# A change to a kernel

A Trainium2 kernel in raw Bass. Each change is traced through the code before it is run; then its result is given, and at the end why.

## The inputs

From the reference program:

~~~python
kernel_name = 'mk_audio_tower_d1_tok_audfeat256_r4_e2b839'
~~~

The reference program's inputs, by name, type and shape:

~~~text
x: float32 [64, 1, 10240]
L0_tok_conv0_w: float32 [128, 1, 10]
L0_tok_conv0_b: float32 [128]
L0_tok_conv1_w: float32 [128, 128, 8]
L0_tok_conv1_b: float32 [128]
L0_tok_conv2_w: float32 [128, 128, 4]
L0_tok_conv2_b: float32 [128]
L0_tok_conv3_w: float32 [128, 128, 4]
L0_tok_conv3_b: float32 [128]
L0_tok_n0_w: float32 [128]
L0_tok_n0_b: float32 [128]
L0_tok_n1_w: float32 [128]
L0_tok_n1_b: float32 [128]
L0_tok_n2_w: float32 [128]
L0_tok_n2_b: float32 [128]
L0_tok_n3_w: float32 [128]
L0_tok_n3_b: float32 [128]
L0_tok_n4_w: float32 [128]
L0_tok_n4_b: float32 [128]
L0_tok_mlp_w1: float32 [128, 512]
L0_tok_mlp_b1: float32 [512]
L0_tok_mlp_w2: float32 [512, 512]
L0_tok_mlp_b2: float32 [512]
L0_tok_mlp_w3: float32 [512, 1]
L0_tok_mlp_b3: float32 [1]
L0_attn_Wq: float32 [64, 64]
L0_attn_bq: float32 [64]
L0_attn_Wk: float32 [64, 64]
L0_attn_bk: float32 [64]
L0_attn_Wv: float32 [64, 64]
L0_attn_bv: float32 [64]
L0_ffn_route_id: int32 [64]
L0_ffn_Wi: float32 [128, 64]
L0_ffn_bi: float32 [128]
L0_ffn_Wr: float32 [2, 16, 128, 128]
L0_ffn_br: float32 [2, 16, 128]
L0_ffn_Ws: float32 [2, 1, 128, 128]
L0_ffn_bs: float32 [2, 1, 128]
L0_ffn_Wo: float32 [64, 128]
L0_ffn_bo: float32 [64]
~~~

## The kernel

This version passes the check below. Parts that the changes do not touch are left out, as marked.

~~~python
import math
from contextlib import ExitStack
import concourse.bass as bass
from concourse import mybir
F32 = mybir.dt.float32
F32R = mybir.dt.float32r
BF16 = mybir.dt.bfloat16
I32 = mybir.dt.int32
ALU = mybir.AluOpType
ACT = mybir.ActivationFunctionType
AX = mybir.AxisListType
P = 128
B = 64
# ... lines 14 to 19 left out
GS = 4
NG = B // GS
# ... lines 22 to 24 left out
NSETS = B // SET
# ... lines 26 to 38 left out
DM = 512
KC = DM // P
LSTEP = 32
LROWS = LSTEP * (KC - 1) + 1
# ... lines 43 to 53 left out
def conv_tiles(g):
    return ([(1, s) for s in range(4)] if g < NG else []) + ([(3, 0)] if 0 <= g - 2 < NG else []) + \
        ([(2, 0), (2, 1)] if 0 <= g - 1 < NG else [])
def norm_tiles(g):
    return ([(2, 0), (2, 1)] if 0 <= g - 2 < NG else []) + \
        ([(1, s) for s in range(4)] if 0 <= g - 1 < NG else []) + ([(3, 0)] if 0 <= g - 3 < NG else [])
# ... lines 60 to 63 left out
LAST = NG + 2
# ... lines 65 to 70 left out
def convs_before(g):
    return before(g, conv_tiles, 2)
# ... lines 73 to 83 left out
def each_iteration(eng, step, before_last=None):
    for g in range(LAST + 1):
        if g == LAST and before_last:
# ... lines 87 to 90 left out
def has(g, what):
    if not isinstance(g, int):
        return True
    return {"conv1": g < NG, "conv2": 0 <= g - 1 < NG, "conv3": 0 <= g - 2 < NG, "next": g + 1 < NG,
            "batch": 0 <= g - 1 and g <= LAST}[what]
def tiles_of(g, tiles, full):
    return tiles(g) if isinstance(g, int) else full
BASE = (("F", [P, B * T3], F32), ("cols", [P, NCOLS], F32), ("ident", [P, P], F32),
        ("bc", [P, 3], F32))
BOTH_FIRST = (("W1", [P, 2, DM], F32R), ("raw", [P, (KC + 1) * DM], F32), ("wc1", [P, 2, 8, P], F32R),
# ... lines 101 to 120 left out
TAIL_EARLY_SECOND = (("wx", [P, 2, NE, EW], F32), ("wsh", [P, 2, EW], F32), ("wattn", [P, 3, P], F32),
                     ("bv", [P, 2, P], F32), ("bo", [P, D], F32), ("wi", [P, P], F32), ("wo", [P, D], F32),
                     ("LG", [B, KC, T3], F32), ("csT", [P, B, 2], F32), ("WM", [P, SLOTS, GS, D], F32),
                     ("FT", [P, W, GS, P], F32), ("st", [P, SLOTS, 3, GS, 6], F32), ("mv", [P, SLOTS, 3, GS, 2], F32),
                     ("sd", [P, SLOTS, 3, 2, GS], F32), ("Xn", [P, SLOTS, 2, P], F32), ("H0", [P, SLOTS, GS, D], F32),
                     ("Xa", [P, SLOTS, 2, GS, D], F32), ("imp", [B, T3], F32), ("impn", [B, T3], F32),
                     ("ones", [B, T3], F32), ("steps_between", [P, GS, 2, D], F32), ("cs_less_n", [P, 2 * GS, D + 1], F32),
                     ("cs", [B, T3 + 1], F32), ("isum", [B, 2], F32), ("iota", [P, D + 1], F32), ("route", [1, B], I32),
                     ("b3", [B, 1], F32), ("power", [P, GS], F32))
def row_bytes(table):
    return sum(math.prod(shape[1:]) * (2 if dt == BF16 else 4) for _, shape, dt in table)
def buffers(nc, base):
    sb = {}
    def lay(at, table):
        for name, shape, dt in table:
            sb[name] = at.enter_context(nc.sbuf_tensor(name, shape, dt))
# ... lines 137 to 163 left out
def pull(steps, n):
    for _ in range(n):
        next(steps, None)
# ... lines 167 to 217 left out
class Signals:
    def __init__(self, nc, ctx):
# ... lines 220 to 228 left out
        self.w2_high = sem("w2_high")
# ... lines 230 to 254 left out
        self.mlp_in = sem("mlp_in")
        self.psetup = sem("psetup")
        self.r_in = [sem(f"r_in{i}") for i in range(RSLOTS)]
        self.conv0_done = sem("conv0_done")
# ... lines 259 to 264 left out
        self.y_done = sem("y_done")
# ... lines 266 to 322 left out
def convolutions(nc, a, sb, s, bank):
# ... lines 324 to 333 left out
    ones_out, wsetup, mlp_in, psetup, r_in, conv0_done = s.ones_out, s.wsetup, s.mlp_in, s.psetup, s.r_in, s.conv0_done
    h0_high, h0_low, h0_pads, conv1_done, conv2_done = s.h0_high, s.h0_low, s.h0_pads, s.conv1_done, s.conv2_done
    conv3_done, y_done, var_done, vs_done, iv_done = s.conv3_done, s.y_done, s.var_done, s.vs_done, s.iv_done
    rs_done, roots_out, wide_in, n_done, relu_done = s.rs_done, s.roots_out, s.wide_in, s.n_done, s.relu_done
    ah_done, al_done, a_pads = s.ah_done, s.al_done, s.a_pads
    raw1, raw2 = raw_weights(sb["raw"])
    W2, z_gelu = second_weights(R), s.z_gelu
    scratch = nc.dram_tensor("scratch", (2 * NTAP, B * T0), F32, kind="Internal").ap()
# ... lines 342 to 346 left out
        at = square_of(tile, par)
# ... lines 348 to 364 left out
    def sync(sp):
# ... lines 366 to 400 left out
        def step(g, par):
# ... lines 402 to 408 left out
            if g == NSETS * SET_GROUPS - SET_GROUPS:
                rows_stored(sp, NSETS - 1)
                for dst, name in ((raw1, "mlp1"), (raw2, "mlp2")):
                    sp.dma_start(dst, a[name]).then_inc(mlp_in, 16)
            rows(0)
            if has(g, "batch"):
# ... lines 415 to 425 left out
    def gpsimd(pool):
        nc.gpsimd.memset(R[:, :, :].bitcast(F32), 1.0).then_inc(ones_out, 1)
        pool.wait_ge(ones_out, 1)
        def low(m):
            pool.wait_ge(high_ready, m + 1)
            at = row_slot(m)
            nc.gpsimd.tensor_tensor(at[:, 1, :], ps[:, m % 3, :], at[:, 0, :].bitcast(F32), ALU.subtract).then_inc(low_ready, 1)
        for m in range(NTAP):
            low(m)
        def load(clip):
            slot = clip % RSLOTS
            if clip % SET == 0:
                rows_stored(pool, clip // SET)
            if clip >= RSLOTS:
                pool.wait_ge(conv0_done, 4 * (clip - RSLOTS) + 4)
            src = scratch[:, clip * T0:(clip + 1) * T0]
            pool.dma_start(R[0:2 * NTAP, slot, :], src).then_inc(r_in[slot], 16)
            pool.dma_start(R[2 * NTAP:TAPROWS, slot, :], src[0:NTAP, :]).then_inc(r_in[slot], 16)
        for clip in range(RSLOTS):
            load(clip)
        def borders0(clip, slot):
            first = (clip + RSLOTS) % SET == 0
            if clip + RSLOTS < B and not first:
                load(clip + RSLOTS)
            waits_behind(pool, x_in, 16, (h0_low, clip * 4 + 4), (conv1_done, clip - 1))
            t = A0[:, slot]
            for (r, c), (r1, c1) in (((2, 0), (2, 1)), ((3, 0), (1, 1)), ((0, T1 + 1), (2, T1)), ((1, T1 + 1), (1, T1))):
                nc.gpsimd.tensor_copy(t[:, :, r, c:c + 1], t[:, :, r1, c1:c1 + 1].bitcast(F32))\
                    .then_inc(h0_pads, 1)
            if clip + RSLOTS < B and first:
                load(clip + RSLOTS)
        def borders(g, n, tile):
            level, s = tile
            if level == 3:
                return
            waits_behind(pool, x_in, 16, (al_done, splits_before(g) + n + 1))
            buf, w, c = (A1, T2, slice(s, s + 1)) if level == 1 else (A2, T3, slice(2 * s, 2 * s + 2))
            nc.gpsimd.tensor_copy(buf[:, :, 1, c, 0:1], buf[:, :, 1, c, 1:2].bitcast(F32)).then_inc(a_pads, 1)
            nc.gpsimd.tensor_copy(buf[:, :, 0, c, w + 1:w + 2], buf[:, :, 0, c, w:w + 1].bitcast(F32))\
                .then_inc(a_pads, 1)
        borders0(0, 0)
        def step(g, par):
            norms = tiles_of(g, norm_tiles, FULLN)
            for m in rows_at(g, 0):
                low(m)
            if has(g, "conv1"):
                for t in range(3):
# ... lines 473 to 478 stand in the diff
                low(m)
            if has(g, "next"):
                borders0(g * 4 + 4, 0)
        each_iteration(pool, step)
    def scalar(act, ahead_steps):
        last = TAPROWS
        for dst, src in ((cols[:, :], a["cols"]), (ident[:, :], a["ident"]),
                         (w0[0:last + 1], a["w0"][0:last + 1]), (w0[last + 1:RROWS], a["w0"][last:last + 1]),
                         (w0k[0:last + 1], a["w0k"][0:last + 1]), (w0k[last + 1:RROWS], a["w0k"][last:last + 1])):
            act.dma_start(dst, src).then_inc(const_in, 16)
        act.wait_ge(gram_steps, 3)
        nc.scalar.activation(Gs[:, :], bank[5][0:NTAP, 0:NTAP], ACT.Copy).then_inc(gram_act, 1)
        act.wait_ge(tg_clear, 1)
        act.wait_ge(gram_act, 1)
        for t in range(1, BLK, 2):
            act.dma_start(TG[STR0 * t:STR0 * t + K0, t, :], Gs[0:K0, :]).then_inc(tg_in, 16)
        def turned_out(j):
            act.wait_ge(turned, j + 1)
            until(act, quad_done, j - 1)
            src = bank[j % 2] if j < NSTEP else bank[7]
            nc.scalar.activation(XT0[0:BW, j % 2, :], src[0:BW, 0:SBLK * P], ACT.Copy).then_inc(xt0_ready, 1)
        def high(m):
            act.wait_ge(scaled, m + 1)
            if row_times(m):
                act.wait_ge(row_out(m), 16 * row_times(m))
            nc.scalar.activation(row_slot(m)[:, 0, :], ps[:, m % 3, :], ACT.Copy).then_inc(high_ready, 1)
        def roots(group):
            act.wait_ge(inv_ready, group + 1)
            nc.scalar.activation(rstd0[:, :], var0[:, :], ACT.Sqrt).then_inc(rstd_ready, 1)
        for j in range(NSTEP):
            turned_out(j)
        roots(0)
        for m in range(NTAP):
            high(m)
        def relu0(clip, slot, r):
            act.wait_ge(conv0_done, clip * 4 + (r + 1))
            until(act, conv1_done, clip - 1)
            nc.scalar.activation(A0[:, slot, 0, r, 1:T1 + 1], P0[r][:, :], ACT.Relu).then_inc(h0_high, 1)
        def centre(g, par, n, tile):
            level, s = tile
            src = conv_bank(g, n)
            done, count = {1: (conv1_done, g * 4 + (s + 1)), 2: (conv2_done, (g - 1) * 2 + (s + 1)),
                           3: (conv3_done, g - 1)}[level]
            act.wait_ge(done, count)
            until(act, n_done, norms_before(g))
            bias = bc[:, level - 1:level]
            nc.scalar.activation(sums_of(par, tile), src[:, :], ACT.Identity, bias=bias)
            until(act, var_done, g - 1 if tile == (1, 0) else g)
            nc.scalar.activation(squares_of(par, tile), src[:, :], ACT.Square, bias=bias).then_inc(y_done, 1)
        def relu(g, par, n, tile):
            level, s = tile
            at = norms_before(g) + n
            slot = n % NRING
            act.wait_ge(n_done, at + 1)
            src = N[:, slot, :]
            if level == 3:
                dst = F[:, bass.ds((g - 3) * (GS * T3), GS * T3)]
            elif level == 1:
                src = src.rearrange("p (q r) -> p r q", r=2)
                dst = AF[:, slot, :].rearrange("p (r q) -> p r q", r=2)
            else:
                src = src.rearrange("p (s q r) -> p r s q", r=2, s=2)
                dst = AF[:, slot, :].rearrange("p (r s q) -> p r s q", r=2, s=2)
            if level != 3:
# ... lines 543 to 553 stand in the diff
            act.wait_ge(iv_done, g * 4)
            until(act, n_done, norms_before(g))
            nc.scalar.activation(rs[:, :], iv[:, :], ACT.Sqrt).then_inc(rs_done, 1)
        act.wait_ge(psetup, 1)
        for r in range(4):
            relu0(0, 0, r)
        def step(g, par):
            tiles = tiles_of(g, conv_tiles, FULL)
            norms = tiles_of(g, norm_tiles, FULLN)
            conv1 = has(g, "conv1")
            for m in rows_at(g, 0):
                high(m)
            if conv1:
                for t in range(3):
                    for r in range(4):
                        relu0(g * 4 + (t + 1), (t + 1) % 2, r)
                        if r == 1 and t == 1 and has(g, "batch"):
                            batch_roots(g)
                        if (t, r) in ((1, 0), (2, 1)):
                            for m in rows_at(g, t):
                                high(m)
                        if r == 2 and step_at(g, t):
                            turned_out(step_at(g, t))
                    if t == 1 and root_at(g):
                        roots(root_at(g))
                    if t == 2:
                        for m in rows_at(g, 3):
                            high(m)
                    centre(g, par, t, tiles[t])
            else:
                pull(ahead_steps, 3)
                batch_roots(g)
            relus = [lambda n=n: relu(g, par, n, norms[n]) for n in range(len(norms))]
# ... lines 587 to 604 stand in the diff
                order.insert(min(2, len(relus)), lambda: turned_out(step_at(g, 3)))
            for work in order:
                work()
            for m in rows_at(g, 4):
                high(m)
        each_iteration(act, step)
    def vector(dve, ahead_steps):
        count = [0]
        def chain(ins):
            count[0] += 1
            ins.then_inc(wsetup, 1)
            dve.wait_ge(wsetup, count[0])
        nc.vector.memset(onesC[:, :], 1.0 / P).then_inc(ones_set, 1)
        nc.vector.memset(XT0[ONES:ONES + 32, :, :], 1.0)
        nc.vector.memset(TG[:, :, :], 0.0).then_inc(tg_clear, 1)
        dve.wait_ge(c0_in, 16)
        dve.wait_ge(gram_steps, 1)
        nc.vector.tensor_tensor(c0c[:, :], c0[:, :], bank[4][:, 0:NTAP], ALU.subtract).then_inc(gram_steps, 1)
        dve.wait_ge(const_in, 96)
        chain(nc.vector.tensor_reduce(w0m[:, 0:1], w0[:, 0, :], AX.X, ALU.add))
        chain(nc.vector.tensor_scalar(w0m[:, 1:2], w0m[:, 0:1], w0k[:, 0:1], 1.0 / P, ALU.mult, ALU.mult))
        chain(nc.vector.tensor_scalar(w0t[:, 0, :], w0[:, 0, :], w0m[:, 1:2], None, ALU.subtract))
        chain(nc.vector.tensor_tensor(w0t[:, 0, :], w0t[:, 0, :], w0[:, 1, :], ALU.mult))
        chain(nc.vector.tensor_copy(w0p[:, :], w0t[:, 0, :]))
        chain(nc.vector.tensor_tensor(w0t[:, 1, :], w0t[:, 0, :], w0p[:, :].bitcast(F32), ALU.subtract))
        chain(nc.vector.tensor_reduce(part0[:, 0:1], ident[0:RROWS, 2 * NTAP:TAPROWS], AX.X, ALU.add))
        chain(nc.vector.tensor_tensor(part0[:, 1:2], part0[:, 0:1], ident[0:RROWS, RROWS - 1:RROWS], ALU.add))
        chain(nc.vector.tensor_scalar(part0[:, 2:3], part0[:, 1:2], -1.0, 1.0, ALU.mult, ALU.add))
        chain(nc.vector.tensor_scalar(w0t[:, 0, :], w0p[:, :].bitcast(F32), part0[:, 2:3], None, ALU.mult))
        chain(nc.vector.memset(W0[:, :].bitcast(F32), 0.0))
        chain(nc.vector.scalar_tensor_tensor(W0[0:RROWS, :], w0t[:, 1, :], part0[:, 1:2], w0t[:, 0, :], ALU.mult, ALU.add))
        def quadratic(j):
            i, d = j % NSTEP, j % 2
            dve.wait_ge(quad_done, j + 1)
            z = quad_bank(j)[:, 0:STEP_T * NTAP].rearrange("p (t k) -> p t k", k=NTAP)
            nc.vector.tensor_tensor(prod[:, d, :].rearrange("p (t k) -> p t k", k=K0), z[:, :, 0:K0],
                                    patches(xs, i), ALU.mult).then_inc(prod_done, 1)
            dve.wait_ge(prod_done, j + 1)
            nc.vector.tensor_reduce(red[:, d, :], prod[:, d, :].rearrange("p (t k) -> p t k", k=K0), AX.X,
                                    ALU.add).then_inc(red_done, 1)
            dve.wait_ge(red_done, j + 1)
            nc.vector.tensor_tensor(var0[:, i * STEP_T:(i + 1) * STEP_T], red[:, d, :], z[:, :, K0], ALU.add)\
                .then_inc(var_ready, 1)
        def scale(m):
# ... lines 649 to 669 left out
        pull(inverse(0), 2)
# ... lines 671 to 690 left out
        pull(split_taps(wc1, 0), 5)
# ... lines 692 to 709 left out
            dve.wait_ge(relu_done, at + 1)
            if level == 1:
                src = AF[:, slot, :].rearrange("p (r q) -> p r q", r=2)
                hi, lo = (A1[:, part, :, s, 1:T2 + 1] for part in range(2))
                until(dve, conv2_done, (g - 1) * 2)
            else:
                src = AF[:, slot, :].rearrange("p (r s q) -> p r s q", r=2, s=2)
                hi, lo = (A2[:, part, :, 2 * s:2 * s + 2, 1:T3 + 1] for part in range(2))
                until(dve, conv3_done, g - 2)
            nc.vector.tensor_copy(hi, src).then_inc(ah_done, 1)
            dve.wait_ge(ah_done, splits_before(g) + n + 1)
            nc.vector.tensor_tensor(lo, src, hi.bitcast(F32), ALU.subtract).then_inc(al_done, 1)
        for r in range(4):
            low0(0, 0, r)
        def step(g, par):
            norms = tiles_of(g, norm_tiles, FULLN)
            conv1 = has(g, "conv1")
            batch = has(g, "batch")
            between = iter(())
            if g == 0:
                between = split_taps(wc23, 8)
            elif batch:
                between = inverse_variances(g)
            for m in rows_at(g, 0):
                scale(m)
            if conv1:
                for r in range(4):
                    low0(g * 4 + 1, 1, r)
                    if not has(g, "next"):
                        if r < 2:
                            w1_part(r)
                        else:
                            pull(ahead_steps, 1)
                    if r >= 1:
                        pull(between, 1)
            pull(between, 5)
            for m in rows_at(g, 1):
                scale(m)
            inverses = inverse(root_at(g), (slice(0, CH // 2), slice(CH // 2, CH))) if root_at(g) else iter(())
            if conv1:
                for r in range(4):
                    low0(g * 4 + 2, 0, r)
                    if r == 0 and step_at(g, 0):
                        quadratic(step_at(g, 0))
# ... lines 754 to 760 stand in the diff
                    quadratic(step_at(g, 1))
                low0(g * 4 + 3, 1, 1)
                for m in rows_at(g, 2):
                    scale(m)
                low0(g * 4 + 3, 1, 2)
                low0(g * 4 + 3, 1, 3)
            for m in rows_at(g, 3):
                scale(m)
            for n in range(8):
                for part in NORM_ORDER[n]:
                    if part < len(norms):
                        normalise(g, par, part, norms[part])
                for part in SPLIT_ORDER[n]:
                    if part < len(norms):
                        split(g, par, part, norms[part])
                if n in (1, 4) and step_at(g, 2 + n // 4):
                    quadratic(step_at(g, 2 + n // 4))
                if n >= 4 and conv1:
                    if has(g, "next"):
                        low0(g * 4 + 4, 0, n - 4)
                    else:
                        w2_low_part(n - 4)
# ... lines 783 to 789 stand in the diff
            dve.wait_ge(vs_done, g)
            for part in range(4):
                c = slice(part * P, (part + 1) * P)
                nc.vector.reciprocal(iv[:, c], vs[:, c]).then_inc(iv_done, 1)
                yield
        def w1_part(part):
            dve.wait_ge(mlp_in, 32)
            if part == 0:
                nc.vector.tensor_copy(sb["W1"][:, 0], raw1).then_inc(s.w1_split, 1)
            else:
                dve.wait_ge(s.w1_split, 1)
                nc.vector.tensor_tensor(sb["W1"][:, 1], raw1, sb["W1"][:, 0].bitcast(F32), ALU.subtract).then_inc(s.w1_split, 1)
        def w2_low_part(k):
            dve.wait_ge(conv0_done, B * 4)
            dve.wait_ge(s.w2_high, k + 1)
            nc.vector.tensor_tensor(W2[:, 1, k, :], raw2[:, k, :], W2[:, 0, k, :].bitcast(F32), ALU.subtract)\
                .then_inc(s.w2_low, 1)
        each_iteration(dve, step)
    def tensor(pe, ahead_steps):
        pe.wait_ge(c0_in, 16)
        pe.wait_ge(ones_set, 1)
        nc.tensor.matmul(bank[4][:, 0:NTAP], onesC[:, :], c0[:, :], start=True, stop=True).then_inc(gram_steps, 1)
        pe.wait_ge(gram_steps, 2)
        nc.tensor.matmul(bank[5][0:NTAP, 0:NTAP], c0c[:, :], c0c[:, :], start=True, stop=True).then_inc(gram_steps, 1)
        pe.wait_ge(const_in, 96)
        nc.tensor.matmul(bank[4][:, 16:19], onesC[:, :], cols[:, CB:CB + 3], start=True, stop=True)\
            .then_inc(gram_steps, 1)
        pe.wait_ge(tg_in, 16 * (BLK + 1))
        def turn(j):
            i, d = j % NSTEP, j % 2
            pe.wait_ge(x_in, 16 * (j // NSTEP + 1))
            until(pe, *((xt0_ready, j - 1) if j < NSTEP else (var_ready, j)))
            dst = bank[d] if j < NSTEP else bank[7]
            o = i * STEP_T * STR0
            for t in range(SBLK):
                mm = nc.tensor.transpose(dst[0:BW, t * P:(t + 1) * P],
                                         xs[:, o + t * BLK * STR0:o + t * BLK * STR0 + BW], ident[:, :])
            mm.then_inc(turned, 1)
        def quad(j):
            pe.wait_ge(xt0_ready, j + 1)
            if j < NSTEP:
                until(pe, var_ready, j - 1)
            for t in range(SBLK):
                c = slice(t * BLK * NTAP, (t + 1) * BLK * NTAP)
                mm = nc.tensor.matmul(quad_bank(j)[:, c], XT0[0:BW + 1, j % 2, t * P:(t + 1) * P],
# ... lines 835 to 841 left out
        def conv0(clip, r, slot):
# ... lines 843 to 846 left out
            nc.tensor.matmul(P0[r][:, :], W0[:, :], R[:, slot, :].rearrange("p (e r q) -> p r e q", e=CHUNKS, r=4)[:, r], start=True, stop=True)\
                .then_inc(conv0_done, 1)
        def conv1(g, s, fill):
            clip = g * 4 + s
            until(pe, y_done, left_before(g, s))
# ... lines 852 to 869 left out
        def conv_small(g, level, s, fill, done):
# ... lines 871 to 875 left out
            until(pe, y_done, left_before(g, at))
# ... lines 877 to 894 left out
            conv_small(g, 2, s, fill, splits_before(g) + norms.index((1, 2 * s + 1)) + 1)
        def conv3(g, fill):
            norms = tiles_of(g, norm_tiles, FULLN)
            conv_small(g, 3, 0, fill, splits_before(g) + norms.index((2, 1)) + 1)
        def variances(g, par):
            tiles = tiles_of(g, conv_tiles, FULL)
            pe.wait_ge(y_done, convs_before(g + 1))
            until(pe, vs_done, g)
            begun = set()
            for tile in sorted(tiles, key=lambda t: lane_of(t)[1]):
                group, turn = lane_of(tile)
                last = tile == max((t for t in tiles if lane_of(t)[0] == group), key=lambda t: lane_of(t)[1])
                mm = nc.tensor.matmul(V[group * VROWS:(group + 1) * VROWS, :], selV[:, turn, :],
                                      squares_of(par, tile), start=group not in begun, stop=last)
                begun.add(group)
            mm.then_inc(var_done, 1)
        pe.wait_ge(psetup, 1)
        for r in range(4):
            conv0(0, r, 0)
        def step(g, par):
            tiles = tiles_of(g, conv_tiles, FULL)
            conv1_on = has(g, "conv1")
            def patch(r):
                if conv1_on and has(g, "next"):
                    conv0(g * 4 + 4, r, 0)
            def fills(s):
                f = {}
                if s == 0 and has(g, "batch"):
                    f[8] = lambda: variances(g - 1, 1 - par)
                if step_at(g, s):
                    f[14 if s < 3 else 22] = lambda: turn(step_at(g, s))
                if s and step_at(g, s - 1):
                    f[4] = lambda: quad(step_at(g, s - 1))
                if s == 3:
                    return f
                f = {**f, **{1 + 5 * r: lambda r=r: conv0(g * 4 + (s + 1), r, (s + 1) % RSLOTS) for r in range(4)}}
                return f
            in_conv3 = {4: lambda: patch(0), 9: lambda: patch(1)}
            if step_at(g, 3):
                in_conv3[6] = lambda: quad(step_at(g, 3))
            in_conv2 = {3: lambda: patch(2), 8: lambda: patch(3)}
            if conv1_on:
                conv1(g, 0, fills(0))
            if g >= NG:
# ... lines 939 to 945 stand in the diff
                conv1(g, 3, fills(3))
            if conv1_on and has(g, "next"):
                conv3(g, in_conv3) if has(g, "conv3") else [work() for work in in_conv3.values()]
                if has(g, "conv2"):
                    conv2(g, 0, in_conv2)
                    conv2(g, 1, {})
                else:
# ... lines 953 to 968 stand in the diff
                pull(ahead_steps, 4)
                conv3(g, {})
        each_iteration(pe, step)
    return Engines(sync, gpsimd, scalar, vector, tensor)
MLP_ORDER = ((2, 0), (1, 0), (1, 1), (2, 1), (1, 2), (1, 3), (2, 2), (2, 3))
PASSES = ((0, 0), (0, 1), (1, 0))
def mlp_order(i):
    return [t for t in MLP_ORDER if t[0] == 2 or i + 1 < NG]
def mlp_before(i):
    return i * 8 + KC
LOGIT_BANK = 2
def z_bank(n):
    return (0, 1, 7)[n % 3]
def bank_free(n):
    return max(n - 2, 0)
MLP_CHUNKS = mlp_before(NG - 1) + KC
class Half:
    def __init__(self, nc, ctx, i):
        self.rows = slice(i * B // 2, (i + 1) * B // 2)
        self.groups = (i + 1) * NG // 2
        self.steps, self.turned, self.ready = (
            ctx.enter_context(nc.semaphore(f"{name}{i}")) for name in ("imp_steps", "cs_turned", "csT_ready"))
def importance_add(nc, dve, half, sb, s):
    r = half.rows
    nc.vector.memset(sb["ones"][r, :], 1.0).then_inc(half.steps, 1)
    nc.vector.memset(sb["cs"][r, 0:1], 0.0).then_inc(half.steps, 1)
    for par in range(2):
        dve.wait_ge(s.logits_in[par], 16 * KC * half.groups // 2)
    nc.vector.tensor_reduce(sb["impn"][r, :], sb["LG"][r, :, :].rearrange("b k t -> b t k"), AX.X, ALU.add).then_inc(half.steps, 1)
def importance_sigmoid(nc, act, half, sb):
    act.wait_ge(half.steps, 3)
    nc.scalar.activation(sb["imp"][half.rows, :], sb["impn"][half.rows, :], ACT.Sigmoid, bias=sb["b3"][half.rows, :])\
        .then_inc(half.steps, 1)
def importance_cumulate(nc, dve, half, sb):
    imp, impn, isum, ones, cs = sb["imp"], sb["impn"], sb["isum"], sb["ones"], sb["cs"]
    r = half.rows
    dve.wait_ge(half.steps, 4)
    nc.vector.tensor_scalar(impn[r, :], imp[r, :], TEMP, None, ALU.add).then_inc(half.steps, 1)
    dve.wait_ge(half.steps, 5)
    nc.vector.tensor_reduce(isum[r, 0:1], impn[r, :], AX.X, ALU.add).then_inc(half.steps, 1)
    dve.wait_ge(half.steps, 6)
    nc.vector.reciprocal(isum[r, 1:2], isum[r, 0:1]).then_inc(half.steps, 1)
    dve.wait_ge(half.steps, 7)
    nc.vector.tensor_scalar(imp[r, :], impn[r, :], isum[r, 1:2], float(D), ALU.mult, ALU.mult).then_inc(half.steps, 1)
    dve.wait_ge(half.steps, 8)
    nc.vector.tensor_tensor_scan(cs[r, 1:T3 + 1], ones[r, :], imp[r, :], 0.0, ALU.mult, ALU.add).then_inc(half.steps, 1)
def importance_turn(nc, pe, half, sb, banks):
    r = half.rows
    pe.wait_ge(half.steps, 9)
    for k in range(2):
        nc.tensor.transpose(banks[k][:, 0:B // 2], sb["cs"][r, 1 - k:1 - k + T3], sb["ident"][r, r]).then_inc(half.turned, 1)
def importance_out(nc, act, half, sb, banks):
    act.wait_ge(half.turned, 2)
    for k in range(2):
        nc.scalar.activation(sb["csT"][:, half.rows, k], banks[k][:, 0:B // 2], ACT.Copy).then_inc(half.ready, 1)
# ... lines 1024 to 1040 left out
def importance_mlp(nc, a, sb, s, bank):
# ... lines 1042 to 1045 left out
    tail_loaded, tail_summed, conv0_done, conv1_done = s.tail_loaded, s.tail_summed, s.conv0_done, s.conv1_done
    var_done, n_done, relu_done, y_done = s.var_done, s.n_done, s.relu_done, s.y_done
    raw1, raw2 = raw_weights(raw)
    W2 = second_weights(R)
# ... lines 1050 to 1055 left out
    def first_parts(par, part, k):
        at = (part * KC + k) * DM
# ... lines 1058 to 1060 left out
    def sync(sp):
        def logit_rows_out(i):
            par, hf = i % 2, i * GS
            sp.wait_ge(logit_rows, i + 1)
            for r in range(KC):
                src = Lrow[LSTEP * r:LSTEP * r + 1, par, :].rearrange("p (b t) -> p b t", t=T3)
                sp.dma_start(LG[hf:hf + GS, r, :], src).then_inc(s.logits_in[par], 16)
        sp.wait_ge(relu_done, norms_before(LAST + 1))
# ... lines 1069 to 1076 left out
        for i in range(2, NG):
# ... lines 1078 to 1093 left out
    def scalar(act, tail_steps):
        def gelu(n, layer, k, i):
            act.wait_ge(z_sums, n + 1)
            if layer == 1:
                if i == 0:
                    act.wait_ge(var_done, NG - 1)
                    until(act, z_low, k)
                elif i == 1:
                    act.wait_ge(var_done, NG)
                    act.wait_ge(z_low, KC)
                else:
                    act.wait_ge(z_low, (i - 1) * KC + (k + 1))
                dst, b = first_layer(i, k), CM1 + k
            else:
                if i < 2:
                    act.wait_ge(n_done, norms_before(NG + i))
# ... lines 1110 to 1113 left out
        def logits(i):
            act.wait_ge(logit_sums, i + 1)
            if i < 2:
                act.wait_ge(s.w1_split, 2)
                act.wait_ge(s.w2_low, KC)
            else:
                act.wait_ge(s.logits_in[i % 2], 16 * KC * (i // 2))
            nc.scalar.activation(Lrow[:, i % 2, :], bank[LOGIT_BANK][0:LROWS, :], ACT.Copy).then_inc(logit_rows, 1)
        for k in range(KC):
            gelu(k, 1, k, 0)
            yield
        for i in range(NG):
            for j, (layer, k) in enumerate(mlp_order(i)):
# ... lines 1127 to 1134 left out
                pull(tail_steps, PRIMED["scalar"].get((i, j), 0))
                yield
        logits(NG - 1)
    def vector(dve, tail_steps):
        def split_f(i):
            if i == 1:
                dve.wait_ge(conv1_done, B)
# ... lines 1142 to 1147 left out
        def split_z(n, i, k):
            dve.wait_ge(z_gelu, n + 1)
            if i < 2:
                dve.wait_ge(conv1_done, B - 1 + i)
            hi, lo = (first_parts(i % 2, part, k) for part in range(2))
            nc.vector.tensor_copy(hi, first_layer(i, k)).then_inc(z_high, 1)
            dve.wait_ge(z_high, i * KC + (k + 1))
            nc.vector.tensor_tensor(lo, first_layer(i, k), hi.bitcast(F32), ALU.subtract).then_inc(z_low, 1)
        dve.wait_ge(relu_done, norms_before(LOOP_FROM + 1))
        part = features(0)
        nc.vector.tensor_copy(part[:, 0, :], F[:, 0:DM]).then_inc(f_high, 1)
        yield
        dve.wait_ge(f_high, 1)
        nc.vector.tensor_tensor(part[:, 1, :], F[:, 0:DM], part[:, 0, :].bitcast(F32), ALU.subtract).then_inc(f_low, 1)
        yield
        split_f(1)
        yield
        for k in range(KC):
            split_z(k, 0, k)
            yield
        for i in range(NG):
            for j, (layer, k) in enumerate(mlp_order(i)):
                if layer == 1:
                    split_z(mlp_before(i) + j, i + 1, k)
                if (i, j) == (9, 1):
                    importance_add(nc, dve, half, sb, s)
                if (i, j) == (9, 6):
                    importance_cumulate(nc, dve, half, sb)
                if j + 1 == len(mlp_order(i)) and i + 2 < NG:
                    split_f(i + 2)
                pull(tail_steps, PRIMED["vector"].get((i, j), 0))
                yield
    def tensor(pe, tail_steps):
        def piece(n, layer, k, i, kc):
            if kc == 0:
                until(pe, z_gelu, bank_free(n))
                if n == 2:
                    pe.wait_ge(s.var_ready, NSETS * NSTEP)
            depth = 1 if layer == 1 else KC
            for at, (w, x) in enumerate(PASSES):
                if layer == 1:
                    lhs, rhs = W1[:, w, k * P:(k + 1) * P], features(i % 2)[:, x, :]
                else:
                    lhs, rhs = W2[:, w, kc, k * P:(k + 1) * P], first_parts(i % 2, x, kc)
                mm = nc.tensor.matmul(bank[z_bank(n)][:, :], lhs, rhs, start=(kc == 0 and at == 0),
                                      stop=(kc == depth - 1 and at == 2))
            if kc == depth - 1:
                mm.then_inc(z_sums, 1)
        def logits(i):
            pe.wait_ge(z_gelu, mlp_before(i) + mlp_order(i).index((2, KC - 1)) + 1)
            if i == 0:
                pe.wait_ge(y_done, convs_before(NG + 1))
            until(pe, logit_rows, i)
            for k in range(KC):
                row = slice(LSTEP * k, LSTEP * k + 1)
                mm = nc.tensor.matmul(bank[LOGIT_BANK][row, :], cols[:, CW3 + k:CW3 + k + 1], second_layer(i % 2, k),
                                      start=True, stop=True)
            mm.then_inc(logit_sums, 1)
        pe.wait_ge(s.w1_split, 2)
        pe.wait_ge(f_low, 1)
        for k in range(KC):
            piece(k, 1, k, 0, 0)
            yield
        pe.wait_ge(s.w2_low, KC)
        for i in range(NG):
            for j, (layer, k) in enumerate(mlp_order(i)):
                n = mlp_before(i) + j
                if j == 0:
                    pe.wait_ge(z_low, i * KC + KC)
                if (layer, k) == (1, 0):
                    pe.wait_ge(f_low, i + 2)
                depth = 1 if layer == 1 else KC
                for kc in range(depth):
                    piece(n, layer, k, i + 1 if layer == 1 else i, kc)
                    if kc + 1 == depth:
                        if j == 0 and i > 0:
                            logits(i - 1)
                        if (i, j) == (10, 0):
                            importance_turn(nc, pe, half, sb, first_banks(bank))
                        pull(tail_steps, PRIMED["tensor"].get((i, j), 0))
                    yield
        logits(NG - 1)
    return Engines(sync, gpsimd, scalar, vector, tensor)
def first_banks(bank):
    return bank[6], bank[3]
def expert_banks(bank):
    return bank[2], bank[7]
ROUNDS = NG // W
LAG = {"front": 2, "first": 1, "second": 0, "experts": -1}
def groups(k, part):
    first = (k + LAG[part]) * W
    return [q for q in range(first, first + W) if 0 <= q < NG]
def pool_attend_experts(nc, a, sb, s, bank, out):
    F, cols, ident, HF, PR, H1, mx, prob_sums = sb["F"], sb["cols"], sb["ident"], sb["HF"], sb["PR"], sb["H1"], sb["mx"], sb["prob_sums"]
    XT, QK, Vt, PT, H1b, GW, O, wx, wattn, bv = sb["XT"], sb["QK"], sb["Vt"], sb["PT"], sb["H1b"], sb["GW"], sb["O"], sb["wx"], sb["wattn"], sb["bv"]
    bo, wi, wo, WM, FT, st, mv, sd, Xn, H0 = sb["bo"], sb["wi"], sb["wo"], sb["WM"], sb["FT"], sb["st"], sb["mv"], sb["sd"], sb["Xn"], sb["H0"]
    Xa, route, power = sb["Xa"], sb["route"], sb["power"]
    constants, wm_steps, f_turned, ft_ready, pooled = s.constants, s.wm_steps, s.f_turned, s.ft_ready, s.pooled
    stats, moments, var_eps, invroot, normed, norm_turned = s.stats, s.moments, s.var_eps, s.invroot, s.normed, s.norm_turned
# ... lines 1247 to 1263 left out
    def sync(sp):
        sp.wait_ge(tail_summed, 1 + 2 * NE // SUMMED)
        sp.wait_ge(s.logit_sums, NG)
# ... lines 1267 to 1274 left out
        for q in range(NG):
            sp.wait_ge(o_ready, q + 1)
            sp.dma_start(out[q * GS:(q + 1) * GS].rearrange("b c d -> c b d"), O[:, q % S]).then_inc(stored[q % S], 16)
            if q + S < NG:
                fetch(q + S)
        for h in range(S):
            sp.wait_ge(stored[h], 16 * (NG // S))
    def gpsimd(pool):
        nc.gpsimd.memset(power[:, :], -0.5).then_inc(constants, 1)
        nc.gpsimd.memset(Vt[:, :, :, D:D + 1], 1.0).then_inc(constants, 1)
        def weights(q):
            pool.wait_ge(halves[q * GS // (B // 2)].ready, 2)
# ... lines 1287 to 1310 left out
    def scalar(act):
# ... lines 1312 to 1316 left out
        def turned(i, src, q):
            act.wait_ge(norm_turned[1 + i], q + 1)
            until(act, (qkv_done, hidden_done[0])[i], q - S + 1)
            nc.scalar.activation(XT[:, q % S, i].rearrange("p a c -> p (a c)"), src(q)[:, 0:2 * P], ACT.Copy)\
# ... lines 1321 to 1335 left out
        def probs_t(q):
            act.wait_ge(probs_turned, q + 1)
            until(act, attended, q - S + 1)
            nc.scalar.activation(PT[:, q % S], second_bank(q)[:, :].rearrange("p (b c) -> p b c", b=GS), ACT.Copy)\
# ... lines 1340 to 1604 left out
            for q in groups(k, "first"):
                turn_pooled(q)
                yield
            for q in groups(k, "experts"):
                hidden0(0, q)
                yield
            for q in groups(k, "experts"):
                hidden0(1, q)
                yield
            for q in groups(k, "second"):
                turn_probs(q)
                yield
            for q in groups(k, "front"):
                pool_time(q)
                yield
            for q in groups(k, "experts"):
                hidden(0, q)
                yield
            for q in groups(k, "second"):
                attend(q)
                yield
            for q in groups(k, "first"):
                turn_normed(0, first_bank, q)
                yield
            for q in groups(k, "experts"):
                hidden(1, q)
                yield
            for q in groups(k, "first"):
                queries_keys(q)
                yield
            for q in groups(k, "experts"):
                outputs(q)
                yield
            for q in groups(k, "first"):
                values(q)
                yield
            if k == 0:
                importance_turn(nc, pe, half, sb, expert_banks(bank))
    return Engines(sync, gpsimd, scalar, vector, tensor)
def second_weights(R):
    return R[:, :, :].rearrange("p w (k n) -> p w k n", k=KC)
def raw_weights(raw):
    return raw[:, 0:DM], raw[:, DM:DM + KC * DM].rearrange("p (k n) -> p k n", k=KC)
NORM_ORDER = ((0, 1), (), (2, 3), (4,), (5,), (6,), (), ())
# ... lines 1649 to 1658 stand in the diff
    return g // SET_GROUPS + 1
def step_at(g, place):
    if set_at(g) < NSETS and g % SET_GROUPS < 2:
        return set_at(g) * NSTEP + (g % SET_GROUPS) * 4 + place
    return 0
def root_at(g):
    return set_at(g) if set_at(g) < NSETS and g % SET_GROUPS == 2 else 0
def rows_at(g, place):
    if set_at(g) >= NSETS:
        return []
    return [set_at(g) * NTAP + k for k in ROWS_AT.get((g % SET_GROUPS, place), ())]
def row_of(tile):
    return {1: ROW1, 2: ROW2, 3: ROW3}[tile[0]] + tile[1]
def lane_of(tile):
    return (tile[1], 0) if tile[0] == 1 else ({(3, 0): 0, (2, 0): 1, (2, 1): 2}[tile], 1)
def square_of(tile, par):
    return NTILE * par if tile == (1, 0) else row_of(tile)
def splits_before(g):
    if isinstance(g, int):
        return sum(len([t for t in norm_tiles(i) if t[0] != 3]) for i in range(g))
    return g * 6 + (10 - 18)
def patches(xs, i):
    w = STEP_T * STR0
    first = xs[:, i * w:(i + 1) * w + STR0]
    return bass.AP(first.tensor, first.offset, [(XW, P), (STR0, STEP_T), (1, K0)])
def kernel(**x):
    import numpy as np
    import concourse.bacc as bacc
    from concourse.bass_utils import run_bass_kernel_spmd
    x = {k.replace("L0_", ""): np.asarray(v) for k, v in x.items()}
    f = np.float32
    def tap_major(w):
        return w.transpose(1, 2, 0)
    rows = np.zeros((K0ROWS, 2, P), f)
    kind = np.zeros((K0ROWS, 4), f)
    for q in range(3):
        for part in range(3):
            r = ROWS * q + NTAP * part
            rows[r:r + K0, 0] = x["tok_conv0_w"][:, 0, :].T
            rows[r + K0, 0] = x["tok_conv0_b"]
            rows[r:r + NTAP, 1] = x["tok_n0_w"]
            kind[r:r + NTAP, 0] = 1
        rows[ROWS * q + 3 * NTAP, 0] = x["tok_n0_b"]
        rows[ROWS * q + 3 * NTAP, 1] = 1
# ... lines 1703 to 1707 left out
    arrays = {
# ... lines 1709 to 1712 left out
        "cols": np.stack([x[f"tok_conv{i}_b"] for i in (1, 2, 3)] + [x[f"tok_n{i}_w"] for i in (1, 2, 3)]
                         + [x[f"tok_n{i}_b"] for i in (1, 2, 3)] + [x["tok_n4_w"], x["tok_n4_b"]]
                         + list(x["tok_mlp_b1"].reshape(KC, P)) + list(x["tok_mlp_b2"].reshape(KC, P))
                         + list(x["tok_mlp_w3"].reshape(KC, P)) + [two(x["attn_bq"]), two(x["attn_bk"]), x["ffn_bi"]], 1),
# ... lines 1717 to 1721 left out
    arrays.update({
        "mlp1": x["tok_mlp_w1"], "mlp2": x["tok_mlp_w2"].reshape(KC, P, DM).transpose(1, 0, 2),
        "b3": np.repeat(x["tok_mlp_b3"][:, None], B, 0),
# ... lines 1725 to 1735 left out
    out = nc.dram_tensor("out", (B, P, D), F32, kind="ExternalOutput").ap()
# ... lines 1737 to 1739 left out
~~~

## The check

Each version is built for the chip and then run in the instruction-level simulator with its race detector on. The run must end, and the outputs must be finite and agree with the reference within bounds. A version can fail by a data race, a semaphore race, a deadlock, NaN or inf, wrong values, a read of memory that it has not written, or a refusal by the build. The simulator fills memory that was never written with NaN and refuses most reads of bytes that still belong to an earlier tile.

## Change 1, to the kernel above

~~~diff
--- before.py
+++ after.py
@@ -473,6 +473,11 @@
                     borders0(g * 4 + (t + 1), (t + 1) % 2)
                     for m in rows_at(g, t + 1):
                         low(m)
+            if has(g, "conv1") and not has(g, "next"):
+                pool.wait_ge(mlp_in, 32)
+                pool.wait_ge(conv0_done, B * 4)
+                for k in range(KC):
+                    nc.gpsimd.tensor_copy(W2[:, 0, k, :], raw2[:, k, :]).then_inc(s.w2_high, 1)
             for n in range(len(norms)):
                 borders(g, n, norms[n])
             for m in rows_at(g, 4):
@@ -543,11 +548,6 @@
                 until(act, al_done, splits_before(g) + max(n - NRING + 1, 0))
             nc.scalar.activation(dst, src, ACT.Relu, scale=cols[:, CG + level - 1:CG + level],
                                  bias=cols[:, CN + level - 1:CN + level]).then_inc(relu_done, 1)
-        def w2_high_part(k):
-            if k == 0:
-                act.wait_ge(mlp_in, 32)
-                act.wait_ge(conv0_done, (B - 1) * 4)
-            nc.scalar.activation(W2[:, 0, k, :], raw2[:, k, :], ACT.Copy).then_inc(s.w2_high, 1)
         def gelu_ahead():
             pull(ahead_steps, 1)
         def batch_roots(g):
@@ -587,18 +587,17 @@
             centres = [lambda n=n: centre(g, par, n, tiles[n]) for n in range(3 if conv1 else 0, len(tiles))]
             ahead = []
             if conv1:
-                ahead = [lambda r=r: relu0(g * 4 + 4, 0, r) for r in range(4)] if has(g, "next") else \
-                    [lambda k=k: w2_high_part(k) for k in range(KC)]
+                ahead = [lambda r=r: relu0(g * 4 + 4, 0, r) for r in range(4)] if has(g, "next") else []
             if conv1:
                 order = relus[:4] + centres[:1] + ahead[:1] + relus[4:5] + ahead[1:2] + relus[5:6] + centres[1:2] \
                     + relus[6:] + ahead[2:] + centres[2:]
                 if not has(g, "next"):
-                    order = relus[:4] + centres[:1] + ahead[:2] + relus[4:5] + ahead[2:3] + relus[5:6] + ahead[3:] + relus[6:] \
-                        + [gelu_ahead] + centres[1:2] + [gelu_ahead] + centres[2:3] + [gelu_ahead] + centres[3:] + [gelu_ahead]
+                    order = relus[:4] + centres[:1] + relus[4:6] + [gelu_ahead] * 2 + centres[1:2] + relus[6:] + [gelu_ahead] \
+                        + centres[2:3] + [gelu_ahead] + centres[3:]
             elif g == NG:
-                order = [gelu_ahead] * 3 + relus[:5] + [gelu_ahead] + relus[5:] + centres + [gelu_ahead]
+                order = [gelu_ahead] * 4 + relus[:2] + [gelu_ahead] + relus[2:4] + [gelu_ahead] + relus[4:] + centres
             elif g == NG + 1:
-                order = [gelu_ahead] * 3 + relus[:2] + [gelu_ahead] + relus[2:] + centres + [gelu_ahead]
+                order = [gelu_ahead] * 4 + relus[:2] + [gelu_ahead] + relus[2:] + centres
             else:
                 order = [gelu_ahead] * 3 + relus
             if step_at(g, 3):
@@ -754,7 +753,7 @@
                     if r in (1, 2):
                         pull(inverses, 1)
             else:
-                pull(ahead_steps, 3)
+                pull(ahead_steps, 6 if g < LAST else 3)
             if conv1:
                 low0(g * 4 + 3, 1, 0)
                 if step_at(g, 1):
@@ -783,7 +782,7 @@
             for m in rows_at(g, 4):
                 scale(m)
             if NG - 1 <= g < LAST:
-                pull(ahead_steps, 5)
+                pull(ahead_steps, 5 if conv1 else 2)
         def inverse_variances(g):
             dve.wait_ge(var_done, g)
             nc.vector.tensor_scalar(vs[:, :], V[:, :], 1.0 / (P - 1), EPS, ALU.mult, ALU.add).then_inc(vs_done, 1)
@@ -939,7 +938,7 @@
                 pull(ahead_steps, 0 if g == NG else 2)
             if g >= NG:
                 variances(g - 1, 1 - par)
-                pull(ahead_steps, 15 if g == NG else 14)
+                pull(ahead_steps, 20 if g == NG else 18)
             if conv1_on:
                 conv1(g, 1, fills(1))
                 conv1(g, 2, fills(2))
@@ -953,16 +952,14 @@
                     for work in in_conv2.values():
                         work()
             elif conv1_on:
-                pull(ahead_steps, 2)
+                pull(ahead_steps, 3)
                 conv3(g, {})
                 conv2(g, 0, {})
                 pull(ahead_steps, 1)
                 conv2(g, 1, {})
-                pull(ahead_steps, 1)
             elif g == NG:
                 pull(ahead_steps, 4)
                 conv3(g, {})
-                pull(ahead_steps, 1)
                 conv2(g, 0, {})
                 conv2(g, 1, {})
             elif g == NG + 1:
@@ -1649,10 +1646,15 @@
 SPLIT_ORDER = ((0,), (1,), (2,), (3,), (4,), (5,), (6,), ())
 INNER_TAPS = ((0, 0), (0, 1), (1, 2), (1, 3))
 BORDER_TAPS = ((1, 0), (1, 1), (0, 2), (0, 3))
+FIRST_WIDE = convs_before(NG - 1) + GS
 def conv_bank_of(g, n):
-    return 2 + (convs_before(g) + n) % 2
+    at = convs_before(g) + n
+    return 2 + at % 2 if at < FIRST_WIDE else (5, 6, 3, 2)[(at - FIRST_WIDE) % 4]
 def left_before(g, n):
-    return max(convs_before(g) + n - 1, 0)
+    at = convs_before(g) + n
+    if at < FIRST_WIDE:
+        return max(at - 1, 0)
+    return at - 3 if at >= FIRST_WIDE + 2 else 0
 SET_GROUPS = SET // GS
 ROWS_AT = {(2, 2): (0, 1), (2, 3): (2, 3), (2, 4): (4, 5), (3, 0): (6, 7), (3, 1): (8, 9, 10)}
 def set_at(g):
~~~

### Trace

Step 1. Hunks in diff order.
- gpsimd step: at g = NG-1 adds waits `mlp_in` 32 and `conv0_done` B*4, then four `tensor_copy` of `raw2` into `W2[:, 0, k, :]`, incrementing `w2_high`.
- scalar: removes `w2_high_part`, with its waits on `mlp_in` 32 and `conv0_done` (B-1)*4.
- scalar step: new orders at g = NG-1, NG and NG+1 of relus, centres and `gelu_ahead`.
- vector step: the pull at the start goes from 3 to 6 for g = NG, NG+1.
- vector step end: the pull goes from 5 to 2 where conv1 is off.
- tensor step: the pull after `variances` goes from 15/14 to 20/18.
- tensor step: at NG-1 pulls go from 2,1,1 to 3,1; at NG the pull between conv3 and conv2 is removed.
- module: conv banks rotate over 5, 6, 3, 2 from `FIRST_WIDE`; `left_before` follows.

Step 2. W2 high on Pool. `raw2` and `W2` (a view of `R`) are in SBUF, so GpSimd may touch both. Pool already writes rounded copies of this kind elsewhere through ACT/DVE tensors, and its own `low(m)` writes `at[:, 1, :]` from a subtract. Readers: DVE `w2_low_part` waits `w2_high` k+1 and `conv0_done` B*4; PE waits `w2_low` KC. `R` is last read by conv0 of clip 63, and Pool waits `conv0_done` 256. That conv0 is issued in fills(2) of g = 15, before any wait that needs W2. `raw2` comes from sync under `mlp_in` 32, the same count as before. The name `W2` is defined in `convolutions`. This hunk closes at the `conv0_done` wait.

Step 3. Bank numbers. NG = 16, LAST = 18. Tiles per g: g0 4, g1 6, g2..g15 7 each, g16 3, g17 1. `convs_before(15)` = 4+6+13*7 = 101, so `FIRST_WIDE` = 105. Position 105 → bank 5, 106 → 6, 107 → 3, 108 → 2, 109 → 5, 110 → 6, 111 → 3. Before that, 103 sits in bank 3 and 104 in bank 2.

Step 4. Does `left_before` cover each reuse? 107 reuses bank 3 from 103 and needs `y_done` 104; it waits 104. 108 reuses bank 2 from 104 and needs 105; it waits 105. 109 waits 106 over tile 105, 110 waits 107 over 106, 111 waits 108 over 107. All are exact. 105 and 106 wait for nothing on `y_done`; their banks 5 and 6 would be conv0 outputs, if `P0` holds them (the definition of `P0` is left out). Conv3 of g = 15 stands behind conv1 of clip 63 on PE, whose operand A0 is produced by `relu0` and `low0` of clip 63. The waits of conv1 are left out, but its operands are the values read out of `P0`. No fault is shown here.

Step 5. PE pull counts. The generator `importance_mlp.tensor` yields once after each of four layer-1 pieces: pulls 1..4. For each i < 15, `mlp_order(i)` has four layer-2 items of 4 yields and four layer-1 items of 1 yield, 20 in all. So i = 0 takes pulls 5..24, and i = 1, j = 0 (layer 2, k 0) takes pulls 25, 26, 27, 28.

Step 6. What does pull 28 run? There kc = 3, so `kc + 1 == depth`, and `if j == 0 and i > 0: logits(i - 1)` holds: after the piece, before the yield, it runs `logits(0)`. That issues `pe.wait_ge(z_gelu, 12)` (4 + 7 + 1) and, since its i == 0, `pe.wait_ge(y_done, convs_before(NG + 1))`, which is 101+7+3 = 111. So every tile through g = 16, positions 0..110, must have been centred.

Step 7. Where does pull 28 fall before the change? g = 15: 2+1+1 = 4. g = 16: 0, then 15, then 4 → 23 ahead of `conv3`, one more → 24 ahead of conv2. g = 17: 2, `variances(16)`, then 14, so pull 28 is the second of those 14, after all g = 16 convolutions were issued. `y_done` 111 is then reachable.

Step 8. And after the change? g = 15: 3 + 1 = 4. g = 16: `pull(ahead_steps, 0 if g == NG else 2)` gives 0; `variances(15, ...)`; `pull(ahead_steps, 20 ...)` → 24; then in `elif g == NG:` the kept `pull(ahead_steps, 4)` → 28; only then `conv3(g, {})`, `conv2(g, 0, {})`, `conv2(g, 1, {})`. Pull 28 therefore lies ahead of positions 108, 109 and 110 in the PE stream.

Step 9. Can `y_done` reach 111 otherwise? It is incremented in `centre`, once per tile. For (3, 0) at g = 16, `centre` does `act.wait_ge(conv3_done, 15)`, and the increment to 15 comes from the conv3 of g = 16, since g = 2 gives the first. That conv3 is behind the blocked wait on PE. So `y_done` stops at 108 while PE wants 111. PE waits on ACT, ACT waits on PE: a cycle independent of timing. The matmuls are in program order, as the Trainium skill's PSUM page describes, and a wait on PE's sequencer holds everything issued behind it; only LDWEIGHTS is pulled ahead (TensorE page), and that cannot run the convolution.

Step 10. Could PE be stuck even earlier? The piece of pull 25 (n = 12) needs `z_gelu` 10. ACT pulls: g = 15 gives 4, the start of g = 16 gives 3, the order gives 4, then one after two relus and one after four: 13 before the centres. So `z_gelu` 10 is reachable, and the 13th gelu (n = 12) needs `z_sums` 13, which pull 28's piece raises before `logits(0)`. It also needs `n_done` `norms_before(17)`, all seven norms of g = 16, with only four relus issued; the ring depth NRING is left out, so this is not decided. `z_gelu` 12 comes from the twelfth gelu. The `y_done` wait is the certain block.

Step 11. Remaining places. DVE pulls 5 at g = 15, then 6+2 at g = 16 against 3+5: same totals, moved ahead of the norms. `split_z` needs gelus that ACT issues in its own early part; parts of that order depend on left-out `inverse_variances` placement details and are left open. `LOGIT_BANK` 2 was last used by position 108, covered by `y_done` 111. The 24 pulls of g = 17 reach nothing new once g = 16 is stuck.

Step 12. Weighing. The bank rotation and the move of W2 high onto Pool hold. The pull counts on PE do not: at g = 16 the 28th pull puts `logits(0)`, with its wait for `y_done` 111, in front of the three convolutions that produce the last three counts. This occurs on every schedule. The forecast is a deadlock.

Verdict before the run: it deadlocks (chance of passing: 3 in 100).

### Result

The version deadlocked.

~~~text
DeadlockException: Deadlock detected!
simulate(): machine quiescent with 24 timeline(s) still parked — deadlock:
  Core 0: DVE waits for ACT, ACT waits for DVE.
  Core 0: DVE is stuck at I-7813 (EventSemaphore, just before kernel.py:718): relu_done (Sem168) is 105 and must be >= 106. ACT I-5024 (Activation, kernel.py:549) would add 1, but comes 2 instructions after I-5021, where ACT is stuck; 6 more instructions would add to it.
  Core 0: ACT is stuck at I-5021 (Activation, kernel.py:1110): n_done (Sem167) is 107 and must be >= 108. DVE I-7819 (TensorTensor, kernel.py:701) would add 1, but comes 4 instructions after I-7813, where DVE is stuck; 4 more instructions would add to it.
  Core 0: SP is stuck at I-444 (DMACopy,
~~~

## Trying a fix

The message, cut at SP, gives DVE at relu_done 106 with 105 reached, and ACT at n_done 108 with 107. Since norms_before(16) = 101, four relus of g = 16 are done. ACT's new order puts its 13th gelu (4 + 3 + 4 + 1 + 1) after relus[2:4]. That gelu, layer 2 of i = 1, waits for norms_before(17) = 108. DVE reaches normalise 6 only behind split 4, which needs relu 4. A repair must put the gelu behind relus[4:]. Placing it after the centres also covers a logits(0) there, likely in the left-out scalar lines. Separately, the PE counts 20 and 4 put pull 28, with logits(0) waiting for y_done 111, ahead of the three g = 16 convolutions; one pull fewer closes that too.

~~~diff
--- before.py
+++ after.py
@@ -596,5 +596,5 @@
                         + centres[2:3] + [gelu_ahead] + centres[3:]
             elif g == NG:
-                order = [gelu_ahead] * 4 + relus[:2] + [gelu_ahead] + relus[2:4] + [gelu_ahead] + relus[4:] + centres
+                order = [gelu_ahead] * 4 + relus[:2] + [gelu_ahead] + relus[2:] + centres + [gelu_ahead]
             elif g == NG + 1:
                 order = [gelu_ahead] * 4 + relus[:2] + [gelu_ahead] + relus[2:] + centres
@@ -939,5 +939,5 @@
             if g >= NG:
                 variances(g - 1, 1 - par)
-                pull(ahead_steps, 20 if g == NG else 18)
+                pull(ahead_steps, 19 if g == NG else 18)
             if conv1_on:
                 conv1(g, 1, fills(1))
~~~

ACT now finishes every relu and centre of g = 16 before gelu 13, so n_done 108 and y_done 111 are reachable. PE stops at pull 27 before those convolutions, and pull 28 opens g = 17. There PE makes 51 pulls before conv3, needing z_gelu 21 and f_low 4, both of which appear independent of that conv3. Left-out waits in gelu, split_f and the banks of P0 remain the risk, but a pass is more likely than not. Chance of passing: 77 in 100.

The patched version passed the check.

The run confirms the schedule with both edits together; neither was run alone, and the patched version was not run on a chip. The patch cures both waits. It gives up gelu 13 before the last relus and the centres of g = 16, and one PE pull ahead of `conv3`. "must put the gelu behind relus[4:]" asks too much: for the reported wait the printed `SPLIT_ORDER` needs only relu 4. With pull 28 in g = 17 the gelu's `z_sums` 13 also comes behind `conv2(g, 1, {})` of g = 16, whose printed split count takes in split 5, and so behind relu 5; relu 6 is in neither chain. "There PE makes 51 pulls before conv3" gives the total from pull 1: g = 17 itself makes 24 of them, 2 + 18 + 4. The scalar `logits(0)` placement was a guess at left-out lines.

## Why change 1 failed

The rule comes from the code and the message: a wait holds every later instruction of its engine. Work pulled from a generator may therefore wait only for counts that are reached without the items now behind it.

Before the change ACT had pulled 12 gelus by the end of g = 16, so the first layer 2 gelu of i = 1 came in g = 17, behind all relus of g = 16. PE had made 24 pulls by then, so `logits(0)` came behind the convolutions. A chip would hang too, since both waits are in the program.

The trace in hindsight. The forecast was right, but by a different cause from the one reported. Steps 6 to 9 decided it: `y_done` 111 against 108 available. They recount correctly and the patched version moves that pull, but no run isolates it.

Step 10 is false in "the ring depth NRING is left out, so this is not decided". `NORM_ORDER` and `SPLIT_ORDER` decide it without NRING: the 108th norm follows the split that needs the fifth relu, and ACT has issued four.

Step 11 is false in "DVE pulls 5 at g = 15". The r = 2 and r = 3 branches add two, so it pulls 7. It also calls the placement of `inverse_variances` left out, while that generator and its pulls in `step` are printed; the doubt does not touch this cycle. Step 4 rested partly on the unprinted `P0`; the patched version keeps the bank rotation and passes.

To carry over. When work pulled from a generator moves earlier between an engine's own steps, number the pulled item, take each semaphore wait in it, and check that the producer engine reaches that count without needing any step now placed behind the item. Do this on every engine whose pulls moved, even after one cycle is found.
